# A change to a kernel

A Trainium2 kernel in raw Bass. Each change is traced through the code before it is run; then its result is given, and at the end why.

## The inputs

The reference program's inputs, by name, type and shape:

~~~text
x: float32 [32, 128, 128]
ctx_1024: float32 [32, 128, 128]
L0_attn_ddlerp_w: float32 [128, 128]
L0_attn_mix_r: float32 [128]
L0_attn_mix_k: float32 [128]
L0_attn_mix_v: float32 [128]
L0_attn_mix_g: float32 [128]
L0_attn_mix_w: float32 [128]
L0_attn_r_w: float32 [128, 128]
L0_attn_k_w: float32 [128, 128]
L0_attn_v_w: float32 [128, 128]
L0_attn_g_w: float32 [128, 128]
L0_attn_w_w: float32 [128, 128]
L0_attn_out_w: float32 [128, 128]
L0_attn_gn_weight: float32 [128]
L0_attn_gn_bias: float32 [128]
L0_xattn_wq_w: float32 [128, 1024]
L0_xattn_wq_b: float32 [1024]
L0_xattn_wk_w: float32 [128, 1024]
L0_xattn_wk_b: float32 [1024]
L0_xattn_wv_w: float32 [128, 1024]
L0_xattn_wv_b: float32 [1024]
L0_xattn_mk: float32 [1, 128, 1024]
L0_xattn_mv: float32 [1, 128, 1024]
L0_xattn_wo_w: float32 [1024, 128]
L0_xattn_wo_b: float32 [128]
L0_ffn_router_w: float32 [8, 128]
L0_ffn_w1: float32 [8, 512, 128]
L0_ffn_b1: float32 [8, 512]
L0_ffn_w2: float32 [8, 128, 512]
L0_ffn_b2: float32 [8, 128]
L1_attn_mask: int32 [2, 256]
L1_attn_Wq: float32 [128, 128]
L1_attn_Wk: float32 [128, 128]
L1_attn_Wv: float32 [128, 128]
L1_attn_gq: float32 [8]
L1_attn_bq: float32 [8]
L1_attn_gk: float32 [8]
L1_attn_bk: float32 [8]
L1_attn_Wo: float32 [128, 128]
L1_attn_bo: float32 [128]
L1_xattn_W_proj: float32 [128, 128]
L1_xattn_b_proj: float32 [128]
L1_ffn_weight: float32 [128, 128]
L1_ffn_bias: float32 [128]
L1_ffn_delta_w: float32 [128, 4]
L1_ffn_delta_act: float32 [1]
~~~

## The kernel

This version passes the check below. Parts that the changes do not touch are left out, as marked.

~~~python
from contextlib import ExitStack
import concourse.bass as bass
from concourse import mybir
F32 = mybir.dt.float32
BF16 = mybir.dt.bfloat16
U32 = mybir.dt.uint32
I32 = mybir.dt.int32
ALU = mybir.AluOpType
ACT = mybir.ActivationFunctionType
AX = mybir.AxisListType
D = 128
T = 128
SEQS = 32
GS = 4
GROUPS = SEQS // GS
N = GS * T
H = 16
DH = D // H
DK = 64
MEM = 128
KEYS = T + MEM
E = 8
F = 512
# ... lines 24 to 36 left out
KEPT_SEMS = ("ld_a", "ld_b", "ld_m")
SEMS = (
    "su_set", "su_dve", "su_act", "su_pe",
    "in_x", "in_ctx", "in_ctxT", "in_ctP", "st_r", "st_v", "rep_r0", "rep_r1", "rep_v0", "rep_v1", "st_out",
    "ln_st", "ln_mv", "ln_ve", "ln_rs",
# ... lines 42 to 51 stand in the diff
)
def decoder(nc, d):
    ctx = ExitStack()
    with ctx:
        def sb(name, shape, dt=F32):
            return ctx.enter_context(nc.sbuf_tensor(name, shape, dt))
        S = {n: ctx.enter_context(nc.semaphore(n)) for n in SEMS}
# ... lines 59 to 63 left out
        P = ctx.enter_context(nc.psum_tensor("P", [128, 8, 512], F32))
        ident = sb("ident", [128, 128])
# ... lines 66 to 75 left out
        wq = sb("wq", [128, H * DK])
# ... lines 77 to 79 left out
        bqs = sb("bqs", [128, 8])
# ... lines 81 to 84 left out
        rw = sb("rw", [128, E])
# ... lines 86 to 88 left out
        b2 = sb("b2", [E, 128])
# ... lines 90 to 99 left out
        xin = sb("xin", [128, GS, 128])
# ... lines 101 to 104 left out
        xT = sb("xT", [128, N])
# ... lines 106 to 112 left out
        QT, KT, V = big1, big2, big3
        Vt = V[:, :, :].rearrange("p a n -> p (a n)").rearrange("p (b n) -> p b n", b=GS)
        hT = big1[:, :, :].rearrange("p (e c) n -> p e c n", e=2)
        R8, KV = big2, big3
# ... lines 117 to 131 left out
        lg = sb("lg", [128, GS, E])
        g_gt = sb("g_gt", [128, GS, E, E])
        g_eq = sb("g_eq", [128, GS, E, E])
        rank = sb("rank", [128, GS, E])
        lse = sb("lse", [128, GS])
        gate = sb("gate", [128, GS, E])
        gT = sb("gT", [E, N])
# ... lines 139 to 146 left out
        xnA = lerp[:, 0, :].rearrange("p (b n) -> p b n", b=GS)
        xTb = lerp[:, 2, :]
# ... lines 149 to 153 left out
        def link(eng, ins):
            dve_steps[0] += 1
            ins.then_inc(S["dve"], 1)
            eng.wait_ge(S["dve"], dve_steps[0])
        def quantise_parts(eng, dst, src, n, factor):
# ... lines 159 to 163 left out
            def scale():
# ... lines 165 to 174 left out
            def spacing():
# ... lines 176 to 181 left out
            def rounding():
                link(eng, nc.vector.scalar_tensor_tensor(out=v[2], in0=v[1], scalar=0.5 * ROUND, in1=v[0],
                                                         op0=ALU.mult, op1=ALU.add))
                link(eng, nc.vector.scalar_tensor_tensor(out=v[0], in0=v[1], scalar=-0.5 * ROUND, in1=v[2],
                                                         op0=ALU.mult, op1=ALU.add))
                return nc.vector.tensor_tensor(o, v[0], bcast(sc, 2, BLK), ALU.mult)
            return scale, spacing, rounding
        def quantise(eng, dst, src, n, factor):
            scale, spacing, rounding = quantise_parts(eng, dst, src, n, factor)
# ... lines 191 to 193 left out
        def ln_heads(dve, s, seqs, src):
            k = s % 2
            for b in seqs:
                nc.vector.bn_stats(st[:, k, b, :], src[:, b, :]).then_inc(S["ln_st"], 1)
            for b in seqs:
                dve.wait_ge(S["ln_st"], GS * s + b + 1)
                nc.vector.bn_aggr(mvs[:, k, b, :], st[:, k, b, :]).then_inc(S["ln_mv"], 1)
            for b in seqs:
                dve.wait_ge(S["ln_mv"], GS * s + b + 1)
                nc.vector.tensor_scalar(ve[:, k, b:b + 1], mvs[:, k, b, 1:2], LN_EPS, None, ALU.add)\
                  .then_inc(S["ln_ve"], 1)
# ... lines 205 to 209 left out
        def ln_tails(dve, s, seqs, src, dst, done):
            k = s % 2
            for b in seqs:
                dve.wait_ge(S["ln_rs"], GS * s + b + 1)
                nc.vector.tensor_scalar(dst[:, b, :], src[:, b, :], mvs[:, k, b, 0:1], rstd[:, k, b:b + 1],
                                        ALU.subtract, ALU.mult).then_inc(S[done], 1)
        ALL = range(GS)
# ... lines 217 to 243 left out
        def xn_transposes(pe, stage, bank):
            pe.wait_ge(S[stage + "_xn"], GS)
            for b in range(GS):
                m = nc.tensor.transpose(P[:, bank, b * T:(b + 1) * T], xn[:, b, :], ident[:, :])
            m.then_inc(S[stage + "_xtp"], 1)
        def xn_channel(act, stage, bank, dst):
            act.wait_ge(S[stage + "_xtp"], 1)
            nc.scalar.copy(dst, P[:, bank, :]).then_inc(S[stage + "_xt"], 1)
# ... lines 252 to 255 left out
        def a_use(pe, u):
            pe.wait_ge(S["a_read"], u)
        def a_tensor_norm(pe):
            pe.wait_ge(S["a_xn"], GS)
            for b in range(GS):
                m = nc.tensor.transpose(a_bank(0)[:, b * T:(b + 1) * T], xnA[:, b, :], ident[:, :])
            m.then_inc(S["a_pe"], 1)
        def a_tensor_dd(pe):
            pe.wait_ge(S["a_read"], 1)
            nc.tensor.matmul(a_bank(1), wA[:, 0, :], XS[:, :, 0:T], start=True, stop=True).then_inc(S["a_pe"], 1)
        def a_tensor_mix(pe, i):
            a_use(pe, 2 + i)
            pe.wait_ge(S["a_lerp"], i + 1)
            nc.tensor.matmul(a_bank(2 + i), wA[:, 1 + i, :], lerp[:, i, :], start=True,
                             stop=True).then_inc(S["a_pe"], 1)
        def a_tensor_g(pe):
            a_use(pe, 6)
            pe.wait_ge(S["a_lerp"], 5)
            for b in range(GS):
                m = nc.tensor.matmul(a_bank(6)[:, b * T:(b + 1) * T], lerp[:, 4, b * T:(b + 1) * T],
                                     wA[:, 5, :], start=True, stop=True)
            m.then_inc(S["a_pe"], 1)
        def a_tensor_o(pe):
            a_use(pe, 7)
            pe.wait_ge(S["a_o"], 1)
# ... lines 281 to 283 left out
            m.then_inc(S["a_pe"], 1)
        def a_tensor_og(pe):
            a_use(pe, 8)
            pe.wait_ge(S["a_og"], 1)
            for b in range(GS):
                m = nc.tensor.transpose(a_bank(8)[:, b * T:(b + 1) * T], aw[:, 4, b * T:(b + 1) * T],
                                        ident[:, :])
            m.then_inc(S["a_pe"], 1)
        def a_tensor_out(pe):
            pe.wait_ge(S["a_read"], 9)
            for b in range(GS):
                m = nc.tensor.matmul(a_bank(9)[:, b * T:(b + 1) * T], aw[:, 5, b * T:(b + 1) * T],
                                     wA[:, 6, :], start=True, stop=True)
            m.then_inc(S["a_pe"], 1)
        def a_got(act, u):
            act.wait_ge(S["a_pe"], u + 1)
        def a_scalar_norm(act):
            a_got(act, 0)
            nc.scalar.copy(XS[:, :, 1:T + 1], b3(a_bank(0))).then_inc(S["a_read"], 1)
        def a_scalar_dd(act):
            a_got(act, 1)
            nc.scalar.activation(aw[:, 0, :], a_bank(1), ACT.Tanh).then_inc(S["a_read"], 1)
            act.wait_ge(S["a_read"], 2)
            nc.scalar.activation(aw[:, 1, :], aw[:, 0, :], ACT.Tanh, scale=0.5).then_inc(S["a_th"], 1)
        def a_scalar_r(act):
            a_got(act, 2)
            nc.scalar.copy(aw[:, 2, :], a_bank(2)).then_inc(S["a_read"], 1)
        def a_scalar_v(act):
            a_got(act, 3)
            nc.scalar.copy(aw[:, 6, :], a_bank(3)).then_inc(S["a_read"], 1)
        def a_scalar_k(act):
            a_got(act, 4)
            nc.scalar.copy(aw[:, 0, :], a_bank(4)).then_inc(S["a_read"], 1)
        def a_scalar_w(act):
            a_got(act, 5)
            nc.scalar.activation(aw[:, 1, :], a_bank(5), ACT.Tanh, scale=0.5).then_inc(S["a_read"], 1)
        def a_scalar_g(act):
            a_got(act, 6)
            nc.scalar.activation(aw[:, 4, :], a_bank(6), ACT.Tanh, scale=0.5).then_inc(S["a_g"], 1)
            nc.scalar.copy(aw[:, 5, :], a_bank(6)).then_inc(S["a_read"], 1)
        def a_scalar_o(act):
            a_got(act, 7)
            nc.scalar.copy(aw[:, 7, :], a_bank(7)).then_inc(S["a_read"], 1)
        def a_scalar_og(act):
            a_got(act, 8)
            nc.scalar.copy(aw[:, 5, :], a_bank(8)).then_inc(S["a_read"], 1)
        def a_sync(sp, beside_b):
            sp.wait_ge(S["a_read"], 3)
            sp.dma_start(d["scr_r"], aw[:, 2, :]).then_inc(S["st_r"], 16)
            sp.wait_ge(S["a_read"], 4)
# ... lines 334 to 336 left out
            for half in range(2):
                rows = slice(4 * half, 4 * half + 4)
                sp.wait_ge(S["st_v"], 16)
                sp.dma_start(KV[:, rows, :],
                             bcast(d["scr_v"].rearrange("(h j) n -> h j n", j=DH)[:, rows, :]
                                   .rearrange("h j n -> h (j n)"), 1, DH)).then_inc(S[f"rep_v{half}"], 16)
                sp.wait_ge(S["st_r"], 16)
# ... lines 344 to 364 stand in the diff
            link(dve, nc.vector.tensor_tensor(b3(aw[:, 3, :]), XS[:, :, 1:T + 1], XS[:, :, 0:T], ALU.subtract))
        def a_vector_base(dve):
            dve.wait_ge(S["a_th"], 1)
            link(dve, nc.vector.tensor_scalar(aw[:, 4, :], aw[:, 1, :], -0.5, 0.5, ALU.mult, ALU.add))
            link(dve, nc.vector.tensor_tensor(aw[:, 3, :], aw[:, 3, :], aw[:, 4, :], ALU.mult))
            link(dve, nc.vector.tensor_tensor(b3(aw[:, 4, :]), XS[:, :, 1:T + 1], b3(aw[:, 3, :]), ALU.subtract))
        def a_vector_mix(dve, lo, hi):
            for i in range(lo, hi):
                nc.vector.scalar_tensor_tensor(out=lerp[:, i, :], in0=aw[:, 3, :], scalar=mix[:, i:i + 1],
                                               in1=aw[:, 4, :], op0=ALU.mult, op1=ALU.add).then_inc(S["a_lerp"], 1)
        def a_vector_decay(dve):
            dve.wait_ge(S["a_read"], 6)
            link(dve, nc.vector.tensor_scalar(aw[:, 1, :], aw[:, 1, :], 0.5 * EXP_MHALF, 0.5 * EXP_MHALF,
                                              ALU.mult, ALU.add))
            nc.vector.memset(b3(aw[:, 1, :])[:, :, 0:1], 0.0).then_inc(S["a_dec"], 1)
            dve.wait_ge(S["a_dec"], 1)
        def a_vector_silu(dve):
            dve.wait_ge(S["a_read"], 7)
            link(dve, nc.vector.tensor_scalar(aw[:, 4, :], aw[:, 4, :], 0.5, 0.5, ALU.mult, ALU.add))
            link(dve, nc.vector.tensor_tensor(aw[:, 5, :], aw[:, 5, :], aw[:, 4, :], ALU.mult))
        def a_vector_scan(dve, j):
            dve.wait_ge(S["a_kv"], j + 1)
            nc.vector.tensor_tensor_scan(KV[:, j, :], aw[:, 1, :], KV[:, j, :], 0.0, ALU.mult,
                                         ALU.add).then_inc(S["a_scan"], 1)
        def a_vector_sr(dve, j):
            dve.wait_ge(S["a_scan"], j + 1)
# ... lines 391 to 398 stand in the diff
            else:
                link(dve, m)
        def a_vector_norm(dve):
            dve.wait_ge(S["a_read"], 8)
            o4 = aw[:, 7, :].rearrange("p (b g c) -> p b g c", b=GS, c=DH)
            w4 = aw[:, 2, :].rearrange("p (b g c) -> p b g c", b=GS, c=DH)
            dve.wait_ge(S["st_r"], 16)
            link(dve, head_norm(dve, o4, w4, o4, H, GN_EPS))
            link(dve, nc.vector.tensor_tensor(b3(aw[:, 7, :]), b3(aw[:, 7, :]), bcast(gnw[:, :], 1, GS), ALU.mult))
            link(dve, nc.vector.tensor_tensor(b3(aw[:, 7, :]), b3(aw[:, 7, :]), bcast(gnb[:, :], 1, GS), ALU.add))
            nc.vector.tensor_tensor(aw[:, 4, :], aw[:, 7, :], aw[:, 5, :], ALU.mult).then_inc(S["a_og"], 1)
        def a_vector_out(dve):
            dve.wait_ge(S["a_pe"], 10)
            nc.vector.tensor_tensor(xin[:, :, :], xin[:, :, :], b3(a_bank(9)), ALU.add).then_inc(S["a_x"], 1)
        B_UNITS = 4 * GS
        LAG_PT, LAG_PV = 2, 3
        def b_ring_order():
            order = []
            for i in range(B_UNITS + LAG_PV):
                if i >= LAG_PV:
                    u = i - LAG_PV
                    if u % 4 == 0 and u >= 4:
                        order.append(("wo", u // 4 - 1))
                    order.append(("pv", u))
# ... lines 423 to 459 stand in the diff
                b, half = c // 2, c % 2
                dve.wait_ge(S["b_vp"], 1 + c if c < 3 else c - 2 + before)
                nc.vector.tensor_tensor(Vt[:, b, half * 512:(half + 1) * 512], P[:, VB[c], :],
                                        bv[:, half * 512:(half + 1) * 512], ALU.add).then_inc(S["b_v"], 1)
# ... lines 464 to 470 stand in the diff
                else:
# ... lines 472 to 480 stand in the diff
                    pe.wait_ge(S["b_exp"], i - 1)
                for cc in range(2):
                    for hh in range(2):
                        bank = P[:, 2 * (i % 2) + hh, :]
                        rows = slice(64 * hh, 64 * hh + 64)
                        q = QT[rows, c0 + cc, b * T:(b + 1) * T]
                        nc.tensor.matmul(bank[:, cc * KEYS:cc * KEYS + T], q, KT[rows, c0 + cc, b * T:(b + 1) * T],
                                         start=True, stop=True)
                        m = nc.tensor.matmul(bank[:, cc * KEYS + T:(cc + 1) * KEYS], q, mkT[rows, c0 + cc, :],
                                             start=True, stop=True)
                m.then_inc(S["b_s"], 1)
            def transposes(i):
                pe.wait_ge(S["b_norm"], i + 1)
                if i == 0:
                    pe.wait_ge(S["b_v"], 3)
# ... lines 496 to 529 left out
            for i in range(B_UNITS + LAG_PV):
# ... lines 531 to 537 left out
                if i >= LAG_PV:
                    values(u)
                if i in beside:
                    beside[i]()
            project(GS - 1)
# ... lines 543 to 554 stand in the diff
                    if i >= 3:
                        act.wait_ge(S["b_pt"], i - 2)
                    for h in range(4):
                        e = nc.scalar.activation(pr[:, i % 3, h * KEYS:(h + 1) * KEYS],
                                                 P[:, 2 * (i % 2) + h // 2, (h % 2) * KEYS:(h % 2 + 1) * KEYS],
                                                 ACT.Exp, bias=nm[:, i % 3, h:h + 1],
                                                 accum_out=rs[:, i % 3, h:h + 1])
                    e.then_inc(S["b_exp"], 1)
                if i >= LAG_PT:
# ... lines 564 to 567 left out
                    nc.scalar.copy(ptS[:, u % 2, :], P[:, 4:6, :].rearrange("p a n -> p (a n)"))\
                      .then_inc(S["b_pts"], 1)
                if i in beside:
                    beside[i]()
        def b_vector(dve, s, prev, nxt):
# ... lines 573 to 600 stand in the diff
            def row_max(i):
                dve.wait_ge(S["b_s"], i + 1)
# ... lines 603 to 633 left out
            for i in range(B_UNITS + LAG_PV):
# ... lines 635 to 638 left out
                if c_pending:
                    ln_tails(dve, s["C"], [c_pending.pop()], x, xn, "c_xn")
                if i >= LAG_PV:
# ... lines 642 to 644 left out
                if i in beside:
                    beside[i]()
            read_ring(todo.pop(0))
# ... lines 648 to 660 stand in the diff
                    if n >= 4:
                        pe.wait_ge(S["c_h"], n - 3)
                    nc.tensor.matmul(P[:, n % 4, :], w1[:, n, :], xT[:, :], start=True, stop=True)\
                      .then_inc(S["c_w1"], 1)
            def down(e):
                pe.wait_ge(S["c_h"], FC * (e + 1))
                if e >= 2:
                    pe.wait_ge(S["c_acc"], e - 1)
                for b in range(GS):
                    bank = b if e == E - 1 else 4 + e % 2
                    for c in range(FC):
                        m = nc.tensor.matmul(P[:, bank, b * T:(b + 1) * T], hT[:, e % 2, c, b * T:(b + 1) * T],
# ... lines 673 to 709 stand in the diff
                    act.wait_ge(S["c_w1"], n + 1)
                    if e >= 2:
                        act.wait_ge(S["c_w2"], e - 1)
                    nc.scalar.activation(hT[:, e % 2, c, :], P[:, n % 4, :], ACT.Gelu,
                                         bias=b1[:, n:n + 1]).then_inc(S["c_h"], 1)
# ... lines 715 to 730 stand in the diff
            dve.wait_ge(S["c_lg"], 1)
            link(dve, nc.vector.tensor_copy(lg[:, :, :], P[:, 5, 0:GS * E].rearrange("p (b e) -> p b e", e=E)))
            other, own = bcast(lg[:, :, :], 2, E), bcast(lg[:, :, :], 3, E)
# ... lines 734 to 737 left out
            link(dve, nc.vector.tensor_reduce(gate[:, :, :], g_gt[:, :, :, :], AX.X, ALU.add))
            link(dve, nc.vector.tensor_scalar(gate[:, :, :], gate[:, :, :], 1.5, None, ALU.is_lt))
            link(dve, nc.vector.tensor_tensor(rank[:, :, :], gate[:, :, :], lg[:, :, :], ALU.mult))
            link(dve, nc.vector.tensor_reduce(lse[:, :], rank[:, :, :], AX.X, ALU.add))
            nc.vector.scalar_tensor_tensor(out=lg[:, :, :], in0=bcast(lse[:, :], 2, E), scalar=-0.5,
                                           in1=lg[:, :, :], op0=ALU.mult, op1=ALU.add).then_inc(S["c_thin"], 1)
# ... lines 744 to 754 stand in the diff
                    dve.wait_ge(S["c_acc"], e)
                for b in range(GS):
                    m = nc.vector.scalar_tensor_tensor(out=x[:, b, :], in0=P[:, 4 + e % 2, b * T:(b + 1) * T],
                                                       scalar=gate[:, b, e:e + 1], in1=x[:, b, :],
                                                       op0=ALU.mult, op1=ALU.add)
                m.then_inc(S["c_acc"], 1)
# ... lines 761 to 794 stand in the diff
                dve.wait_ge(S["a_x"], 1)
                layer_norm(dve, s["B"], xin, xn, "b_xn")
            add(6)
            dve.wait_ge(S["c_acc"], E - 1)
            for b in range(GS):
                dve.wait_ge(S["c_w2"], E + b)
                nc.vector.scalar_tensor_tensor(out=x[:, b, :], in0=P[:, b, b * T:(b + 1) * T],
                                               scalar=gate[:, b, E - 1:E], in1=x[:, b, :],
                                               op0=ALU.mult, op1=ALU.add).then_inc(S["c_acc"], 1)
                dve.wait_ge(S["c_acc"], E + b)
# ... lines 805 to 813 left out
        def h_tensor(pe, nxt):
            def scores(i):
                e, n, r = i // D_UNITS, i // 2, i % 2
                b = n % GS
                rows = slice(64 * r, 64 * r + 64)
# ... lines 819 to 864 left out
            for i in range(H_UNITS + LAG_PV):
                if i < H_UNITS:
                    scores(i)
                u = i - LAG_PV
                if u % 2 == 0 and u >= 2:
                    project(u // 2 - 1)
                if 0 <= i - LAG_PT < H_UNITS:
# ... lines 872 to 886 stand in the diff
                    u = i - LAG_PT
# ... lines 888 to 890 left out
                    nc.scalar.copy(ptS[:, u % 2, :], P[:, 4:6, :].rearrange("p a n -> p (a n)"))\
# ... lines 892 to 902 left out
        def h_vector(dve, s, nxt):
# ... lines 904 to 932 left out
            for i in range(H_UNITS + LAG_PV):
# ... lines 934 to 939 left out
                if 1 <= i <= H_UNITS:
# ... lines 941 to 951 stand in the diff
                    pool.wait_ge(S["h_s"], 2 * n - 2)
# ... lines 953 to 966 left out
            for b in range(GS):
                values(b)
                ln_pow(pool, s["E"], [b])
# ... lines 970 to 973 left out
                                        bcast(mask8[:, :], 2, T), ALU.mult)
# ... lines 975 to 1020 stand in the diff
            dve.wait_ge(S["d_sq"], 1)
            v3 = hn_v[:, :].rearrange("p (b g) -> p b g", b=GS)
            y3 = hn_y[:, :].rearrange("p (b g) -> p b g", b=GS)
            link(dve, nc.vector.tensor_reduce(v3, qkq.rearrange("p b (g c) -> p b g c", c=DH), AX.X, ALU.add))
            link(dve, nc.vector.tensor_scalar(hn_v[:, :], hn_v[:, :], 1.0 / DH, LN_EPS, ALU.mult, ALU.add))
            inv_sqrt(dve, hn_v[:, :], hn_y[:, :], hn_t[:, :])
            nc.vector.tensor_tensor(qkn.rearrange("p b (g c) -> p b g c", c=DH),
                                    P[:, 0:4, 0:256].rearrange("p b (g c) -> p b g c", c=DH),
                                    bcast(y3, 3, DH), ALU.mult).then_inc(S["d_qkn"], 1)
            v = P[:, 0:4, 256:384].rearrange("p b (a c) -> p b a c", a=4)
            for j in range(4):
                m = nc.vector.tensor_copy(vm[:, :, :, 40 * j:40 * j + 8], v[:, :, :, 8 * j:8 * j + 8])
# ... lines 1033 to 1044 stand in the diff
            nc.scalar.activation(xT[:, b * T:(b + 1) * T], P[:, 7, b * T:(b + 1) * T], ACT.Copy,
                                 scale=DH ** -0.5).then_inc(S["e_xt"], 1)
        def f_tensor_transposes(pe):
            pe.wait_ge(S["f_xq"], 1)
            for b in range(GS):
                m = nc.tensor.transpose(P[:, 7, b * T:(b + 1) * T], xf[:, b, :], ident[:, :])
            m.then_inc(S["f_tp"], 1)
        def f_tensor_product(pe):
            pe.wait_ge(S["f_t"], 1)
            for b in range(GS):
                m = nc.tensor.matmul(P[:, 7, b * T:(b + 1) * T], xfT[:, b * T:(b + 1) * T], wqT[:, :],
                                     start=True, stop=True)
            m.then_inc(S["f_mm"], 1)
        def f_scalar(act):
            act.wait_ge(S["f_tp"], 1)
            nc.scalar.copy(xfT, P[:, 7, :]).then_inc(S["f_t"], 1)
        def f_vector_norm(dve, s):
            ln_tails(dve, s["F"], ALL, y, xf, "f_xn")
            dve.wait_ge(S["f_xn"], GS)
            link(dve, nc.vector.tensor_tensor(y, y, bcast(bias4[:, 3, :], 1, GS), ALU.add))
        def f_vector_out(dve):
            dve.wait_ge(S["f_mm"], 1)
            nc.vector.tensor_tensor(y, y, P[:, 7, :].rearrange("p (b n) -> p b n", b=GS), ALU.add)\
              .then_inc(S["f_y"], 1)
        def f_store(sp, rows):
            sp.wait_ge(S["f_y"], 1)
            sp.dma_start(d["out"][rows].rearrange("b t c -> t b c"), y).then_inc(S["st_out"], 16)
# ... lines 1072 to 1085 left out
        loads_m = [
# ... lines 1087 to 1093 left out
        with nc.Block() as block:
            @block.sync
            def _(sp):
                sp.dma_start(xin[:, :, :], d["x"][0:GS].rearrange("b t c -> t b c")).then_inc(S["in_x"], 16)
# ... lines 1098 to 1100 left out
                sp.wait_ge(S["a_pe"], 7)
# ... lines 1102 to 1111 left out
            def _(pe):
# ... lines 1113 to 1115 left out
                for i in range(4):
                    a_tensor_mix(pe, i)
                a_tensor_g(pe)
                pe.wait_ge(S["su_dve"], 1)
                nc.tensor.transpose(P[:, 5, 0:128], xf[:, 0, :], ident[:, :]).then_inc(S["su_pe"], 1)
                a_tensor_o(pe)
                a_tensor_og(pe)
                a_tensor_out(pe)
                xn_transposes(pe, "b", 7)
                pe.wait_ge(S["ld_b"], 16 * len(loads_b))
# ... lines 1126 to 1133 stand in the diff
                act.wait_ge(S["ld_a"], 16 * len(loads_a))
                nc.scalar.mul(bqs[:, :], bqk[:, 0, :], DK ** -0.5)
                nc.scalar.activation(pol[:, :], dlt[:, :], ACT.Tanh, scale=4.0).then_inc(S["su_act"], 1)
                a_scalar_norm(act)
                a_scalar_dd(act)
                a_scalar_r(act)
                a_scalar_v(act)
                a_scalar_k(act)
                a_scalar_w(act)
                a_scalar_g(act)
                act.wait_ge(S["su_pe"], 1)
                nc.scalar.copy(wqT[:, :], P[:, 5, 0:128])
                a_scalar_o(act)
                a_scalar_og(act)
# ... lines 1148 to 1154 stand in the diff
                nc.vector.memset(mhalf[:, :], -0.5).then_inc(S["su_set"], 1)
                nc.vector.memset(vm[:, :, :, :], 0.0)
                dve.wait_ge(S["su_set"], 2)
                dve.wait_ge(S["in_x"], 16)
                layer_norm(dve, 0, xin, xnA, "a_xn")
                dve.wait_ge(S["ld_a"], 16 * len(loads_a))
                a_vector_diff(dve)
                a_vector_base(dve)
                a_vector_mix(dve, 0, 5)
# ... lines 1164 to 1170 left out
                link(dve, nc.vector.tensor_tensor(w3, w3, bcast(hn_m[:, 0:32], 2, DH), ALU.subtract))
# ... lines 1172 to 1177 left out
                    link(dve, nc.vector.tensor_scalar(sfac[:, :], sfac[:, :], 1.0, None, ALU.add))
                link(dve, nc.vector.tensor_scalar(sfac[:, :], sfac[:, :], 0.25, None, ALU.mult))
# ... lines 1180 to 1189 stand in the diff
                layer_norm(dve, 1, xin, xn, "b_xn")
                dve.wait_ge(S["ld_b"], 16 * len(loads_b))
                b_vector_values(dve, (3, 4, 5, 6, 7), 0)
        nc.all_engine_barrier(sems_to_clear=all_sems)
        def group(g, prev, nxt):
            dve_steps[0] = 0
            s = {n: k for k, n in enumerate(("F" if prev else "") + ("ACBDE" if nxt else "CDE"))}
            with nc.Block() as block:
                @block.sync
                def _(sp):
# ... lines 1200 to 1210 left out
                    if nxt:
                        a_sync(sp, True)
                        sp.wait_ge(S["a_pe"], 7)
# ... lines 1214 to 1253 left out
        with nc.Block() as block:
# ... lines 1255 to 1269 left out
            def _(dve):
                ln_heads(dve, 0, ALL, y)
                f_vector_norm(dve, {"F": 0})
                quantise(dve, xf, xf, GS, sfac[:, 4:5]).then_inc(S["f_xq"], 1)
# ... lines 1274 to 1318 left out
~~~

## The check

Each version is built for the chip and then run in the instruction-level simulator with its race detector on. The run must end, and the outputs must be finite and agree with the reference within bounds. A version can fail by a data race, a semaphore race, a deadlock, NaN or inf, wrong values, a read of memory that it has not written, or a refusal by the build. The simulator fills memory that was never written with NaN and refuses most reads of bytes that still belong to an earlier tile.

## Change 1, to the kernel above

~~~diff
--- before.py
+++ after.py
@@ -42,10 +42,10 @@
     "a_xn", "b_xn", "c_xn", "d_xn", "e_xn", "f_xn", "b_xtp", "c_xtp", "d_xtp", "e_xtp",
     "b_xt", "c_xt", "d_xt", "e_xt",
     "dve",
-    "a_pe", "a_read", "a_th", "a_g", "a_lerp", "a_dec", "a_kv", "a_scan", "a_sr", "a_o", "a_og", "a_x",
+    "a_pe", "a_read", "a_th", "a_g", "a_lerp", "a_dec", "a_kv", "a_scan", "a_o", "a_og", "a_x",
     "b_qp", "b_kp", "b_vp", "b_k", "b_v", "b_q", "b_x",
     "b_s", "b_max", "b_exp", "b_norm", "b_pt", "b_pts", "b_pv", "b_ring", "b_wo",
-    "c_lg", "c_th", "c_thin", "c_gate", "c_gtp", "c_gt", "c_b2", "c_b2x", "c_w1", "c_h", "c_w2", "c_acc",
+    "c_lg", "c_th", "c_thin", "c_gate", "c_gtp", "c_gt", "c_b2", "c_w1", "c_h", "c_w2", "c_acc",
     "d_qkv", "d_sq", "d_qkn", "d_qkp", "d_q", "d_k", "d_vm", "e_vm",
     "h_km0", "h_km", "h_s", "h_max", "h_exp", "h_norm", "h_pt", "h_pts", "h_pv", "h_ring", "h_wo",
     "f_xq", "f_tp", "f_t", "f_mm", "f_y",
@@ -344,21 +344,12 @@
                 sp.dma_start(R8[:, rows, :],
                              bcast(d["scr_r"].rearrange("(h j) n -> h j n", j=DH)[:, rows, :]
                                    .rearrange("h j n -> h (j n)"), 1, DH)).then_inc(S[f"rep_r{half}"], 16)
-        SR_POOL = 3
         def a_gpsimd(pool):
             def kv(j):
                 pool.wait_ge(S[f"rep_v{j // 4}"], 16)
                 nc.gpsimd.tensor_tensor(KV[:, j, :], KV[:, j, :], aw[:, 0, :], ALU.mult).then_inc(S["a_kv"], 1)
-            def sr(j):
-                pool.wait_ge(S["a_scan"], j + 1)
-                pool.wait_ge(S[f"rep_r{j // 4}"], 16)
-                nc.gpsimd.tensor_tensor(KV[:, j, :], KV[:, j, :], R8[:, j, :], ALU.mult).then_inc(S["a_sr"], 1)
             pool.wait_ge(S["a_read"], 5)
-            for j in range(4):
-                kv(j)
-            for j in range(4, DH):
-                if j - 4 < SR_POOL:
-                    sr(j - 4)
+            for j in range(DH):
                 kv(j)
         def a_vector_diff(dve):
             dve.wait_ge(S["a_read"], 1)
@@ -391,8 +382,6 @@
             dve.wait_ge(S[f"rep_r{j // 4}"], 16)
             link(dve, nc.vector.tensor_tensor(KV[:, j, :], KV[:, j, :], R8[:, j, :], ALU.mult))
         def a_vector_add(dve, j):
-            if j < SR_POOL:
-                dve.wait_ge(S["a_sr"], j + 1)
             m = nc.vector.tensor_tensor(aw[:, 3, :], KV[:, 0, :] if j == 1 else aw[:, 3, :], KV[:, j, :], ALU.add)
             if j == DH - 1:
                 m.then_inc(S["a_o"], 1)
@@ -423,37 +412,43 @@
             order.append(("wo", GS - 1))
             return {key: n for n, key in enumerate(order)}, order
         b_ring, b_order = b_ring_order()
+        def q_bank(c):
+            return c if c < 4 else 6 + c % 2
         def b_tensor_queries(pe, lo, hi, beside_c):
             for c in range(lo, hi):
-                if c >= 4:
-                    pe.wait_ge(S["b_q"], c - 3)
-                elif beside_c:
+                if c >= 6:
+                    pe.wait_ge(S["b_q"], c - 1)
+                elif c < 4 and beside_c:
                     pe.wait_ge(S["c_acc"], E + c)
-                nc.tensor.matmul(P[:, c % 4, :], wq[:, c * 128:(c + 1) * 128], xTb, start=True, stop=True)\
+                nc.tensor.matmul(P[:, q_bank(c), :], wq[:, c * 128:(c + 1) * 128], xTb, start=True, stop=True)\
                   .then_inc(S["b_qp"], 1)
-        def b_tensor_keys(pe):
-            for c in range(8):
+        def b_tensor_keys(pe, lo, hi):
+            for c in range(lo, hi):
                 if c >= 2:
                     pe.wait_ge(S["b_k"], c - 1)
+                else:
+                    pe.wait_ge(S["b_q"], c + 7)
                 nc.tensor.matmul(P[:, 6 + c % 2, :], wk[:, c * 128:(c + 1) * 128], ctP, start=True, stop=True)\
                   .then_inc(S["b_kp"], 1)
-        VB = {0: 4, 1: 5, 2: 7, 3: 0, 4: 1, 5: 2, 6: 3, 7: 0}
+        VB = {0: 4, 1: 5, 2: 7, 3: 7, 4: 7, 5: 0, 6: 1, 7: 2}
         def b_tensor_values(pe, chunks, before=3):
             for c in chunks:
-                if c == 7:
+                if c == 3:
+                    pe.wait_ge(S["b_k"], 8)
+                elif c == 4:
                     pe.wait_ge(S["b_v"], before + 1)
                 nc.tensor.matmul(P[:, VB[c], :], ctP[:, (c // 2) * T:(c // 2 + 1) * T],
                                  wv[:, (c % 2) * 512:(c % 2 + 1) * 512], start=True, stop=True)\
                   .then_inc(S["b_vp"], 1)
-        def b_scalar_keys(act):
-            for c in range(8):
+        def b_scalar_keys(act, lo, hi):
+            for c in range(lo, hi):
                 act.wait_ge(S["b_kp"], c + 1)
                 nc.scalar.activation(KT[:, c, :], P[:, 6 + c % 2, :], ACT.Identity, bias=bqk[:, 1, c:c + 1])\
                   .then_inc(S["b_k"], 1)
         def b_scalar_queries(act, lo, hi):
             for c in range(lo, hi):
                 act.wait_ge(S["b_qp"], 1 + c)
-                nc.scalar.activation(QT[:, c, :], P[:, c % 4, :], ACT.Identity, bias=bqs[:, c:c + 1],
+                nc.scalar.activation(QT[:, c, :], P[:, q_bank(c), :], ACT.Identity, bias=bqs[:, c:c + 1],
                                      scale=DK ** -0.5).then_inc(S["b_q"], 1)
         def b_vector_values(dve, chunks, before=3):
             for c in chunks:
@@ -464,7 +459,7 @@
         def b_tensor(pe, prev, nxt):
             beside = {0: lambda: b_tensor_values(pe, (0,)), 1: lambda: b_tensor_values(pe, (1, 2))}
             if prev:
-                beside.update({5: lambda: f_tensor_transposes(pe), 6: lambda: f_tensor_product(pe)})
+                beside.update({6: lambda: f_tensor_transposes(pe), 7: lambda: f_tensor_product(pe)})
             def a_start():
                 if prev:
                     pe.wait_ge(S["f_y"], 1)
@@ -472,9 +467,9 @@
                     pe.wait_ge(S["b_v"], 3)
                 a_tensor_norm(pe)
             if nxt:
-                beside.update({8: a_start, 9: lambda: a_tensor_dd(pe), 11: lambda: a_tensor_mix(pe, 0),
-                               12: lambda: a_tensor_mix(pe, 1), 13: lambda: a_tensor_mix(pe, 2),
-                               14: lambda: a_tensor_mix(pe, 3), 15: lambda: a_tensor_g(pe)})
+                beside.update({9: a_start, 10: lambda: a_tensor_dd(pe), 13: lambda: a_tensor_mix(pe, 0),
+                               14: lambda: a_tensor_mix(pe, 1), 15: lambda: a_tensor_mix(pe, 2),
+                               16: lambda: a_tensor_mix(pe, 3), 17: lambda: a_tensor_g(pe)})
             def scores(i):
                 b, c0 = i // 4, 2 * (i % 4)
                 if i >= 2:
@@ -543,12 +538,12 @@
         def b_scalar(act, prev, nxt):
             beside = {}
             if prev:
-                beside.update({5: lambda: f_scalar(act)})
-            if nxt:
-                beside.update({8: lambda: a_scalar_norm(act), 9: lambda: a_scalar_dd(act),
-                               11: lambda: a_scalar_r(act), 12: lambda: a_scalar_v(act),
-                               13: lambda: a_scalar_k(act), 14: lambda: a_scalar_w(act),
-                               15: lambda: a_scalar_g(act)})
+                beside.update({6: lambda: f_scalar(act)})
+            if nxt:
+                beside.update({9: lambda: a_scalar_norm(act), 10: lambda: a_scalar_dd(act),
+                               13: lambda: a_scalar_r(act), 14: lambda: a_scalar_v(act),
+                               15: lambda: a_scalar_k(act), 16: lambda: a_scalar_w(act),
+                               17: lambda: a_scalar_g(act)})
             for i in range(B_UNITS + LAG_PT):
                 if i < B_UNITS:
                     act.wait_ge(S["b_max"], i + 1)
@@ -573,28 +568,21 @@
             def a_first():
                 dve.wait_ge(S["in_x"], 16)
                 ln_heads(dve, s["A"], ALL, xin)
-            def a_lerps():
-                a_vector_base(dve)
-                a_vector_mix(dve, 0, 2)
             beside = {}
             scale, spacing, rounding = quantise_parts(dve, xf, xf, GS, sfac[:, 4:5])
             if prev:
-                beside.update({2: scale, 3: spacing, 4: lambda: rounding().then_inc(S["f_xq"], 1),
-                               7: lambda: f_vector_out(dve)})
-            if nxt:
-                beside.update({5: a_first, 6: lambda: ln_tails(dve, s["A"], ALL, xin, xnA, "a_xn"),
-                               9: lambda: a_vector_diff(dve), 10: a_lerps,
-                               11: lambda: a_vector_mix(dve, 2, 4), 12: lambda: a_vector_mix(dve, 4, 5),
-                               16: lambda: a_vector_decay(dve), 17: lambda: a_vector_silu(dve)})
-            def first_beside():
-                b_vector_values(dve, (0,))
-                if prev:
-                    ln_heads(dve, s["F"], ALL, y)
+                beside.update({2: lambda: f_vector_norm(dve, s), 3: scale, 4: spacing,
+                               5: lambda: rounding().then_inc(S["f_xq"], 1), 8: lambda: f_vector_out(dve)})
+            if nxt:
+                beside.update({6: a_first, 7: lambda: ln_tails(dve, s["A"], ALL, xin, xnA, "a_xn"),
+                               10: lambda: a_vector_diff(dve), 11: lambda: a_vector_base(dve),
+                               12: lambda: a_vector_mix(dve, 0, 2), 13: lambda: a_vector_mix(dve, 2, 4),
+                               14: lambda: a_vector_mix(dve, 4, 5), 18: lambda: a_vector_decay(dve)})
             def second_beside():
                 b_vector_values(dve, (1, 2))
                 if prev:
-                    f_vector_norm(dve, s)
-            beside.update({0: first_beside, 1: second_beside})
+                    ln_heads(dve, s["F"], ALL, y)
+            beside.update({0: lambda: b_vector_values(dve, (0,)), 1: second_beside})
             nc.vector.tensor_tensor(x[:, :, :], xin[:, :, :], bcast(bias4[:, 0, :], 1, GS), ALU.add)\
               .then_inc(S["b_x"], 1)
             dve.wait_ge(S["b_x"], 1)
@@ -648,13 +636,11 @@
             assert not todo
             ln_tails(dve, s["C"], [c_pending.pop()], x, xn, "c_xn")
         def c_tensor(pe, nxt):
-            xn_transposes(pe, "c", 4)
-            pe.wait_ge(S["c_xt"], 1)
-            for b in range(GS):
-                m = nc.tensor.matmul(P[:, 5, b * E:(b + 1) * E], xT[:, b * T:(b + 1) * T], rw[:, :],
-                                     start=True, stop=True)
-            m.then_inc(S["c_lg"], 1)
-            pe.wait_ge(S["ld_m"], 16 * len(loads_m))
+            def router():
+                for b in range(GS):
+                    m = nc.tensor.matmul(P[:, 5, b * E:(b + 1) * E], xT[:, b * T:(b + 1) * T], rw[:, :],
+                                         start=True, stop=True)
+                m.then_inc(S["c_lg"], 1)
             def up(e):
                 for c in range(FC):
                     n = e * FC + c
@@ -673,37 +659,38 @@
                                              w2[:, e * FC + c, :], start=(c == 0), stop=(c == FC - 1))
                     if e == E - 1 or b == GS - 1:
                         m.then_inc(S["c_w2"], 1)
+            xn_transposes(pe, "c", 4)
+            pe.wait_ge(S["ld_m"], 16 * len(loads_m))
+            pe.wait_ge(S["c_xt"], 1)
             up(0)
+            router()
             up(1)
+            down(0)
+            up(2)
             pe.wait_ge(S["c_gate"], 1)
             for b in range(GS):
-                m = nc.tensor.transpose(P[0:E, 4, b * T:(b + 1) * T], gate[:, b, :], ident[:, :])
+                m = nc.tensor.transpose(P[0:E, 6, b * T:(b + 1) * T], gate[:, b, :], ident[:, :])
             m.then_inc(S["c_gtp"], 1)
+            down(1)
             pe.wait_ge(S["c_gt"], 1)
             for b in range(GS):
-                m = nc.tensor.matmul(P[:, 5, b * T:(b + 1) * T], gT[:, b * T:(b + 1) * T], b2[:, :],
+                m = nc.tensor.matmul(P[:, 6, b * T:(b + 1) * T], gT[:, b * T:(b + 1) * T], b2[:, :],
                                      start=True, stop=True)
             m.then_inc(S["c_b2"], 1)
-            down(0)
-            up(2)
-            pe.wait_ge(S["c_b2x"], 1)
-            down(1)
             for e in range(3, E):
                 up(e)
-                if nxt and e == E - 1:
-                    a_tensor_out(pe)
+                if nxt and e == 6:
+                    a_tensor_og(pe)
                 down(e - 1)
-                if nxt and e == 5:
+                if nxt and e == 4:
                     a_tensor_o(pe)
                 if nxt and e == 6:
-                    a_tensor_og(pe)
+                    a_tensor_out(pe)
             if nxt:
                 xn_transposes(pe, "b", 7)
             down(E - 1)
         def c_scalar(act, prev, nxt):
             xn_channel(act, "c", 4, xT[:, :])
-            act.wait_ge(S["c_thin"], 1)
-            nc.scalar.activation(rank[:, :, :], lg[:, :, :], ACT.Tanh).then_inc(S["c_th"], 1)
             def hidden(e):
                 for c in range(FC):
                     n = e * FC + c
@@ -715,16 +702,19 @@
             act.wait_ge(S["ld_m"], 16 * len(loads_m))
             hidden(0)
             hidden(1)
+            act.wait_ge(S["c_thin"], 1)
+            nc.scalar.activation(rank[:, :, :], lg[:, :, :], ACT.Tanh).then_inc(S["c_th"], 1)
+            hidden(2)
             act.wait_ge(S["c_gtp"], 1)
-            nc.scalar.copy(gT[:, :], P[0:E, 4, :]).then_inc(S["c_gt"], 1)
-            for e in range(2, E):
-                if nxt and e == 6:
+            nc.scalar.copy(gT[:, :], P[0:E, 6, :]).then_inc(S["c_gt"], 1)
+            for e in range(3, E):
+                if nxt and e == 5:
                     if prev:
                         act.wait_ge(S["st_out"], 16)
                     a_scalar_o(act)
-                if nxt and e == 7:
+                hidden(e)
+                if nxt and e == 6:
                     a_scalar_og(act)
-                hidden(e)
             if nxt:
                 xn_channel(act, "b", 7, xTb)
         def c_vector(dve, s, nxt):
@@ -744,11 +734,8 @@
             dve.wait_ge(S["c_th"], 1)
             link(dve, nc.vector.tensor_scalar(rank[:, :, :], rank[:, :, :], 0.5, 0.5, ALU.mult, ALU.add))
             nc.vector.tensor_tensor(gate[:, :, :], gate[:, :, :], rank[:, :, :], ALU.mult).then_inc(S["c_gate"], 1)
-            dve.wait_ge(S["c_b2"], 1)
+            dve.wait_ge(S["c_gate"], 1)
             dve.wait_ge(S["c_xn"], GS)
-            nc.vector.tensor_tensor(x[:, :, :], x[:, :, :], P[:, 5, :].rearrange("p (b n) -> p b n", b=GS), ALU.add)\
-              .then_inc(S["c_b2x"], 1)
-            dve.wait_ge(S["c_b2x"], 1)
             def add(e):
                 dve.wait_ge(S["c_w2"], e + 1)
                 if e >= 1:
@@ -761,34 +748,34 @@
             def scans(*rows):
                 for j in rows:
                     a_vector_scan(dve, j)
-            if nxt:
-                scans(0)
+            def outputs(*rows):
+                for j in rows:
+                    a_vector_sr(dve, j)
+                    if j >= 1:
+                        a_vector_add(dve, j)
+            if nxt:
+                a_vector_silu(dve)
+                scans(0, 1, 2)
             add(0)
             if nxt:
-                scans(1, 2)
+                scans(3)
+                outputs(0, 1, 2)
+            dve.wait_ge(S["c_b2"], 1)
+            dve.wait_ge(S["c_acc"], 1)
+            link(dve, nc.vector.tensor_tensor(x[:, :, :], x[:, :, :], P[:, 6, :].rearrange("p (b n) -> p b n", b=GS),
+                                              ALU.add))
             add(1)
             if nxt:
-                scans(3, 4)
-                a_vector_sr(dve, 3)
-                a_vector_add(dve, 1)
+                scans(4, 5, 6)
+                outputs(3, 4)
             add(2)
             if nxt:
-                a_vector_sr(dve, 4)
-                scans(5, 6)
-                a_vector_add(dve, 2)
-                a_vector_add(dve, 3)
-                a_vector_add(dve, 4)
-                a_vector_sr(dve, 5)
-                a_vector_add(dve, 5)
+                scans(7)
+                outputs(5, 6, 7)
             add(3)
             if nxt:
-                scans(7)
-                for j in (6, 7):
-                    a_vector_sr(dve, j)
-                    a_vector_add(dve, j)
+                a_vector_norm(dve)
             add(4)
-            if nxt:
-                a_vector_norm(dve)
             add(5)
             if nxt:
                 a_vector_out(dve)
@@ -872,15 +859,17 @@
                     transposes(i - LAG_PT)
                 if i >= LAG_PV:
                     values(u)
-                e_tensor(pe, i)
+                e_tensor(pe, i, nxt)
+                if nxt and i < 2:
+                    b_tensor_values(pe, (3 + i,))
+                if i == LAG_PV - 1 and nxt:
+                    pe.wait_ge(S["b_k"], 8)
                 if nxt and i == H_UNITS + 1:
                     pe.wait_ge(S["h_exp"], H_UNITS)
-                    b_tensor_values(pe, (3, 4))
-            if nxt:
-                b_tensor_values(pe, (5,))
+                    b_tensor_values(pe, (5, 6))
+            if nxt:
+                b_tensor_values(pe, (7,))
             project(2 * GS - 1)
-            if nxt:
-                b_tensor_values(pe, (6, 7))
         def h_scalar(act):
             for i in range(H_UNITS + LAG_PT):
                 if i >= LAG_PT:
@@ -941,11 +930,13 @@
                     normalise(i - 1)
                 if i >= LAG_PV and i % 2 == 0:
                     read_outputs(i // 2 - 2)
+                if nxt and i < 2:
+                    b_vector_values(dve, (3 + i,))
                 if nxt and i == H_UNITS + 2:
-                    b_vector_values(dve, (3, 4))
+                    b_vector_values(dve, (5, 6))
             read_projected(2 * GS - 1)
             if nxt:
-                b_vector_values(dve, (5, 6, 7))
+                b_vector_values(dve, (7,))
         def h_gpsimd(pool, s):
             def keys(n):
                 if n >= 2:
@@ -975,46 +966,50 @@
         def d_tensor(pe, nxt):
             if nxt:
                 pe.wait_ge(S["b_xt"], 1)
-                b_tensor_queries(pe, 0, 5, True)
+                b_tensor_queries(pe, 0, 4, True)
             xn_transposes(pe, "d", 4)
             if nxt:
-                b_tensor_queries(pe, 5, 8, True)
-                pe.wait_ge(S["b_q"], 8)
+                b_tensor_queries(pe, 4, 6, True)
+                pe.wait_ge(S["b_q"], 4)
             pe.wait_ge(S["d_xt"], 1)
             for b in range(GS):
                 m = nc.tensor.matmul(P[:, b, 0:384], xT[:, b * T:(b + 1) * T], wD[:, :], start=True, stop=True)
             m.then_inc(S["d_qkv"], 1)
             if nxt:
                 pe.wait_ge(S["in_ctP"], 16)
-                b_tensor_keys(pe)
+                b_tensor_queries(pe, 6, 8, True)
+                b_tensor_keys(pe, 0, 5)
             pe.wait_ge(S["d_qkn"], 1)
             for k in (1, 0):
                 for b in range(GS):
                     m = nc.tensor.transpose(P[:, 4 + k, b * T:(b + 1) * T], qkn[:, b, k * 128:(k + 1) * 128],
                                             ident[:, :])
                 m.then_inc(S["d_qkp"], 1)
+            if nxt:
+                b_tensor_keys(pe, 5, 8)
             pe.wait_ge(S["d_q"], 1)
             pe.wait_ge(S["d_vm"], 1)
-            if nxt:
-                pe.wait_ge(S["b_k"], 8)
         def d_scalar(act, prev, nxt):
             if nxt:
-                b_scalar_queries(act, 0, 5)
+                b_scalar_queries(act, 0, 4)
             xn_channel(act, "d", 4, xT[:, :])
             if nxt:
-                b_scalar_queries(act, 5, 8)
+                b_scalar_queries(act, 4, 6)
             if prev:
                 act.wait_ge(S["st_out"], 16)
             act.wait_ge(S["d_qkv"], 1)
             nc.scalar.activation(qkq[:, :, :], P[:, 0:4, 0:256], ACT.Square).then_inc(S["d_sq"], 1)
             if nxt:
-                b_scalar_keys(act)
+                b_scalar_queries(act, 6, 8)
+                b_scalar_keys(act, 0, 5)
             act.wait_ge(S["d_qkp"], 1)
             nc.scalar.activation(kTd, P[:, 5, :], ACT.Identity, bias=gbqk[:, 3:4], scale=gbqk[:, 2:3])\
               .then_inc(S["d_k"], 1)
             act.wait_ge(S["d_qkp"], 2)
             nc.scalar.activation(qT, P[:, 4, :], ACT.Identity, bias=gbqk[:, 1:2], scale=gbqk[:, 0:1])\
               .then_inc(S["d_q"], 1)
+            if nxt:
+                b_scalar_keys(act, 5, 8)
         def d_vector(dve):
             dve.wait_ge(S["d_xn"], GS)
             link(dve, nc.vector.tensor_tensor(x[:, :, :], x[:, :, :], bcast(bias4[:, 1, :], 1, GS), ALU.add))
@@ -1033,12 +1028,14 @@
             m.then_inc(S["d_vm"], 1)
             dve.wait_ge(S["d_k"], 1)
             spread_keys(nc.vector, kTd, 0).then_inc(S["h_km0"], 1)
-        def e_tensor(pe, i):
+        def e_tensor(pe, i, nxt):
             if 6 <= i < 6 + 2 * GS and i % 2 == 0:
                 b = i // 2 - 3
                 pe.wait_ge(S["e_xn"], b + 1)
                 if b:
                     pe.wait_ge(S["e_xt"], b)
+                elif nxt:
+                    pe.wait_ge(S["b_v"], 5)
                 nc.tensor.transpose(P[:, 7, b * T:(b + 1) * T], xn[:, b, :], ident[:, :]).then_inc(S["e_xtp"], 1)
         def e_scalar(act, b):
             act.wait_ge(S["e_xtp"], b + 1)
@@ -1126,8 +1123,7 @@
                 pe.wait_ge(S["b_xt"], 1)
                 b_tensor_queries(pe, 0, 8, False)
                 pe.wait_ge(S["in_ctP"], 16)
-                b_tensor_keys(pe)
-                pe.wait_ge(S["b_q"], 8)
+                b_tensor_keys(pe, 0, 8)
                 b_tensor_values(pe, (3, 4, 5, 6, 7), 0)
             @block.scalar
             def _(act):
@@ -1148,7 +1144,7 @@
                 xn_channel(act, "b", 7, xTb)
                 act.wait_ge(S["ld_b"], 16 * len(loads_b))
                 b_scalar_queries(act, 0, 8)
-                b_scalar_keys(act)
+                b_scalar_keys(act, 0, 8)
             @block.vector
             def _(dve):
                 nc.vector.memset(XS[:, :, :], 0.0).then_inc(S["su_set"], 1)
@@ -1180,10 +1176,9 @@
                 quantise(dve, xf[:, 0:1, :], wf[:, :].unsqueeze(1), 1, sfac[:, 0:4]).then_inc(S["su_dve"], 1)
                 for j in range(DH):
                     a_vector_scan(dve, j)
-                for j in range(1, DH):
-                    if j >= SR_POOL:
-                        a_vector_sr(dve, j)
-                    a_vector_add(dve, j)
+                    a_vector_sr(dve, j)
+                    if j >= 1:
+                        a_vector_add(dve, j)
                 a_vector_norm(dve)
                 a_vector_out(dve)
                 dve.wait_ge(S["a_x"], 1)
~~~

### Trace

1. The diff in order.
 - SEMS: `a_sr` and `c_b2x` go.
 - `a_gpsimd`: the `sr` products leave Pool, and `kv(j)` runs for j = 0..7. `a_vector_add` loses its `a_sr` wait.
 - `q_bank`: queries 4..7 move from banks 0..3 to 6, 7, 6, 7. Keys take `lo, hi` and wait on `b_q`. `VB` puts value chunks 3 and 4 in bank 7, and 5, 6, 7 in banks 0, 1, 2.
 - `b_tensor`, `b_scalar`, `b_vector`: `beside` slots move one or two later, and silu leaves B.
 - `c_tensor`, `c_scalar`, `c_vector`: the router follows `up(0)`, the gate transpose and b2 product use bank 6, and the A tail is re-slotted.
 - `h_tensor`, `h_vector`: values 3, 4 at i = 0, 1; 5, 6 near the end; 7 last.
 - `d_tensor`, `d_scalar`: queries split 4/2/2, keys 5/3. `e_tensor` gains `nxt`.
 - Setup block: matching calls, and DVE does all `sr`.

2. Semaphore removal and Pool. Does any printed wait still name `a_sr` or `c_b2x`? None does. `kv(j)` increments `a_kv`, and `a_vector_scan` waits `a_kv >= j + 1`. `a_vector_sr` waits `a_scan >= j + 1` and `rep_r{j // 4}`, then links. In `outputs(0, 1, 2)`, sr(0) is linked, sr(1) is linked, then add(1) reads KV 0 and 1. For j = 7 the add increments `a_o` once. Every row is scanned before its product: 0..3 before outputs 0..2, 4..6 before 3 and 4, 7 before 5..7. Setup uses the same order per row. This closes.

3. Query banks. Queries 0..3 wait `c_acc >= E + c`. `c_acc` is 7 after add(6), then 8..11 for the last four adds, so bank c is read. Queries 4 and 5 have no wait. Bank 7 last held the b transpose, and PE waited `b_xt`. Bank 6 last held the b2 product, read by DVE before add(1), while PE already waited `c_acc >= 11`. Query 6 waits `b_q >= 5`, so query 4 is out of bank 6; query 7 waits 6. Key 0 waits `b_q >= 7`, key 1 waits 8, key 2 waits `b_k >= 1`. Each is the previous user of that bank.

4. QT shares big1 with hT. Could query 4 overwrite hT rows that `down(7)` reads? ACT waits `b_qp >= 5`, from a matmul issued after `down(7)`. The Trainium skill's page on TensorE states that matmuls complete in program order. This closes.

5. D stage cycle check. PE issues q0..3, transposes, q4, q5, then waits `b_q >= 4`, which frees banks 0..3 for `d_qkv`. ACT runs q0..3, `d_xt`, q4, q5, the square, q6, q7 and keys 0..4. PE key 4 waits `b_k >= 3`. PE then transposes k and q, and issues keys 5, 6, 7 waiting for `b_k` 4, 5, 6. ACT has given 5, then does `d_k`, `d_q` and key 5, making 6. PE waits `d_q` only after key 7, and `d_qkp` is already 2, so nothing cycles.
 Queries 6 and 7 now read `xTb` after the square writes `qkq`. Whether `qkq` or `qkn` shares bytes with `lerp[:, 2, :]` stands in lines left out.

6. Values. In the group, chunk 3 at i = 0 waits `b_k >= 8`: key 7 was bank 7's last user. Chunk 4 waits `b_v >= 4`. DVE at i = 0 waits `b_vp >= 3 - 2 + 3 = 4` and raises `b_v` to 4, at i = 1 to 5. `e_tensor` first writes bank 7 at i = 6 and waits `b_v >= 5`. Chunks 5 and 6 (banks 0, 1) follow `h_exp >= H_UNITS`; so does chunk 7 in bank 2. DVE takes 7 last, and PE issues 7 before the last project, so no wait crosses. Setup has `before = 0`: chunk 3 waits `b_k` 8, chunk 4 waits `b_v` 1, chunks 5..7 use banks emptied by queries 0..2, and keys had waited `b_q` 8.
 Vt is big3, as is KV. KV's last reader, the j = 7 add, is on DVE before `a_vector_norm`, well ahead of h. Whether an h buffer also sits in big3 is in lines left out.

7. B slots. PE and DVE loops run i = 0..18, ACT 0..17. The last slots are 17, 17 and 18, so none is dropped. F: DVE rounding at 5, PE transpose 6, ACT 6, PE product 7, DVE out 8, PE `a_start` 9 after `f_y`. A: XS copy 9, dd 10, diff 10, base 11, lerps 0, 1 at 12, PE mix at 13 and 14, lerps 2, 3 at 13 for PE 15 and 16, lerp 4 at 14 for PE 17. Decay at 18 needs `a_read >= 6`, made by ACT at 16.
 Does the layer-norm order break? With `prev`, F = 0, A = 1, C = 2. F heads are at 1, A heads at 6. The first C row needs the `wo` 0 ring entry, made at i = 7, so A's `ln_st` counts come first. This closes.

8. C start. PE: `up(0)`, router to bank 5, `up(1)` after hidden(0), `down(0)` to bank 4, `up(2)` needing `c_h` 5..8 from hidden(1). ACT after hidden(1) waits `c_thin`, which DVE gives after `c_lg`; no cycle. `down(0)` overwrites bank 4, whose read is covered by `c_xt`. `down(1)` overwrites bank 5, where lg was read before `c_gate`, which PE awaited. hidden(2) waits `c_w2 >= 1`, already met. `c_gt` follows, then b2 overwrites bank 6 after the gT copy. Bank 6's ring reads were DVE instructions preceding `c_gate`, if the ring sits there.

9. x accumulation. add(0) now precedes the b2 add. DVE waits `c_gate` and `c_xn >= GS`, so gate is written and the tails are done. The b2 add waits `c_b2` and `c_acc >= 1`, and is linked; add(1) follows. x receives the same terms. The VectorE page warns that DRAIN does not protect a same-engine read-after-write; these waits do.

10. C's A tail. Silu waits `a_read >= 7`, from ACT slot 17, and is linked before norm reads `aw[:, 5, :]`. At e = 4, after `down(3)`, PE waits `a_o`, made after add(2), which needs only `down(2)`. ACT takes it before hidden(5). DVE norm follows add(3). At e = 6, PE og waits `a_og` before `down(5)`; norm needs `a_read` 8 and `st_r` 16, neither of which needs `down(5)`. ACT hidden(6) needs `up(6)` and `c_w2 >= 5` from `down(4)`, both earlier. Then `a_read` 9 releases `a_tensor_out`. `down(6)` needs `c_acc >= 5`, add(4); `down(7)` needs 6, add(5), before `a_vector_out`. The b transposes wait `b_xn`, which comes after DVE read `a_bank(9)`. All close.

11. Weighing. No printed line shows a fault. The riskiest new accesses are value chunks 3 and 4 in bank 7 during early h, closed by `pe.wait_ge(S["b_k"], 8)`, `before + 1` and `pe.wait_ge(S["b_v"], 5)`. The remaining doubt is aliasing in lines left out: the early V writes to big3 and the later reads of `xTb`. The forecast is a pass.

Verdict before the run: it passes the check (chance of passing: 77 in 100).

### Result

The version passed the check.

## Why change 1 passed

A near version failed with a data race:

~~~text
RaceCondition: Single-core race (core 0)
READ(gate) without proper synchronization with prior op WRITE(gate) which is DVE instruction #3274, but this READ is only synchronized with DVE instructions through #3273.
Prior Instruction I-8167 : DVE TensorTensor wait:S[dve]>=38 out=[dt.float32@gate_set:[[32, 128], [1, 32]]] in=[dt.float32@gate_set:[[32, 128], [1, 32]], dt.float32@rank_set:[[32, 128], [1, 32]]] op=AluOpType.mult  update:S[c_gate]++1
[cut]
~~~

From that version to this one:

~~~diff
--- before.py
+++ after.py
@@ -735,4 +735,5 @@
             link(dve, nc.vector.tensor_scalar(rank[:, :, :], rank[:, :, :], 0.5, 0.5, ALU.mult, ALU.add))
             nc.vector.tensor_tensor(gate[:, :, :], gate[:, :, :], rank[:, :, :], ALU.mult).then_inc(S["c_gate"], 1)
+            dve.wait_ge(S["c_gate"], 1)
             dve.wait_ge(S["c_xn"], GS)
             def add(e):
@@ -761,4 +762,5 @@
                 outputs(0, 1, 2)
             dve.wait_ge(S["c_b2"], 1)
+            dve.wait_ge(S["c_acc"], 1)
             link(dve, nc.vector.tensor_tensor(x[:, :, :], x[:, :, :], P[:, 6, :].rearrange("p (b n) -> p b n", b=GS),
                                               ALU.add))
~~~

The riskiest place is `add(0)` on the Vector engine. Before the change, `dve.wait_ge(S["c_b2"], 1)` stood ahead of every `add`. It proved the gate write complete indirectly, because PE waited `c_gate` before the transposes that lead to `c_b2`. Now `down(0)` is issued before `pe.wait_ge(S["c_gate"], 1)`, so the `c_w2` count that admits `add(0)` says nothing about `gate`. The `c_b2` wait comes after `add(0)`.

The new `dve.wait_ge(S["c_gate"], 1)` restores the order. The near version lacks it. Its message names the pair: a read of `gate` synchronized only through DVE #3273, while the write is #3274, the multiply that updates `c_gate`. The deciding rule comes from the message and agrees with the Trainium skill's VectorE page: order on one queue, DRAIN included, does not make a read-after-write safe.

The second added line, `dve.wait_ge(S["c_acc"], 1)`, orders `add(0)`'s writes of `x` before the b2 add. `c_b2` does not, since neither `down(0)` nor `down(1)` waits `c_acc`. A version lacking only that line was not run. With `nxt`, linked Vector steps stand between each of these pairs. Likely the message arises where `nxt` is false and they are absent.

On a chip. No chip run of this version is shown, and a pass in the simulator leaves that open.

The trace in hindsight. The forecast was right. Step 9 decided it: "DVE waits `c_gate` and `c_xn >= GS`, so gate is written", with `c_acc >= 1` before the b2 add. It did not say that the old `c_b2` wait used to cover `gate`, and step 11 ranked bank 7 as riskier.

One sentence of step 5 is too strong: queries 6 and 7 wait for `in_ctP` 16, which does not need the square, and for `b_q` 5 and 6, which ACT gives before the square, so nothing orders their reads of `xTb` after the write of `qkq`; the two may overlap.

Steps 5 and 6 left aliasing open (`qkq` or `qkn` with `xTb`, h buffers with big3), and step 8 guessed where the ring sits ("if the ring sits there"). The pass settles that the simulator finds no fault there; it does not show the layout.

To carry over. When a wait is moved below work it used to precede, list every write it proved complete through another engine, same-engine Vector writes included, and check that each earlier reader still has a wait or an explicit drain ahead of it that covers the write, also in the branch where interleaved work is absent.
